# A change to a kernel

A Trainium2 kernel in raw Bass. Each change is traced through the code before it is run; then its result is given, and at the end why.

## The inputs

From the reference program:

~~~python
kernel_name = 'mk_metaformer_d1_conv_nhwc768_r4_41262d'
~~~

The reference program's inputs, by name, type and shape:

~~~text
x: float32 [4, 32, 32, 192]
L0_conv_Wq: float32 [192, 192]
L0_conv_bq: float32 [192]
L0_conv_Wk: float32 [192, 192]
L0_conv_bk: float32 [192]
L0_conv_Wv: float32 [192, 192]
L0_conv_bv: float32 [192]
L0_conv_Wp: float32 [192, 192]
L0_conv_bp: float32 [192]
L0_conv_rel_h: float32 [63, 16]
L0_conv_rel_w: float32 [63, 16]
L0_ffn_w1: float32 [768, 192]
L0_ffn_b1: float32 [768]
L0_ffn_alpha_w1: float32 [768]
L0_ffn_alpha_a1: float32 [192]
L0_ffn_w2: float32 [192, 768]
L0_ffn_b2: float32 [192]
L0_ffn_alpha_w2: float32 [192]
L0_ffn_alpha_a2: float32 [768]
~~~

## The kernel

This version passes the check below. Parts that the changes do not touch are left out, as marked.

~~~python
from contextlib import ExitStack
import concourse.bass as bass
from concourse import mybir
F32 = mybir.dt.float32
F16 = mybir.dt.float16
BF16 = mybir.dt.bfloat16
ALU = mybir.AluOpType
ACT = mybir.ActivationFunctionType
AX_X = mybir.AxisListType.X
P = 128
BATCH, GRID, C = 4, 32, 192
SEQ = GRID * GRID
TOKENS = BATCH * SEQ
NH = 12
HD = C // NH
QUAD = 4
# ... lines 17 to 21 left out
GROUP = 512
TILES = GROUP // P
GROUPS = TOKENS // GROUP
HID = 768
HT = HID // P
KT = SEQ // P
SLOT = 32
BLK = GRID // 2
MAGIC = 1.5 * 2.0 ** 23
QN, QP = -8.0, 7.0
def need(eng, sem, value):
    if not isinstance(value, int) or value > 0:
        eng.wait_ge(sem, value)
class Group:
    def __init__(self, it, s):
        self.it, self.s, self.n = it, s, it * 2 + s
        self.first = isinstance(it, int) and self.n == 0
        self.last = isinstance(it, int) and self.n == GROUPS - 1
    def after(self, k):
        return Group(self.it + (self.s + k) // 2, (self.s + k) % 2)
FIRST, LAST = Group(0, 0), Group(GROUPS // 2 - 1, 1)
def each_group(eng, emit):
    for s in range(2):
        emit(Group(0, s))
    with eng.Fori(1, GROUPS // 2 - 1) as it:
# ... lines 47 to 50 left out
class Phase:
# ... lines 52 to 60 left out
    def ps(self, name, shape, dt):
        return self.stack.enter_context(self.nc.psum_tensor(f"{self.name}_{name}", shape, dt))
# ... lines 63 to 76 left out
class Operands(Keep):
# ... lines 78 to 81 left out
    A_AT, B_AT, MAX_ROW = 4 * HD, 4 * HD + 2 * BLK, 4 * HD + 2 * BLK + 2 * (BLK - 1)
    N_LOADS = 4 + 4 + 1 + 2 * (4 + 5)
    assert MAX_ROW == P - 2
    def __init__(self, nc, stack, kept, qk_dram, v_dram, bias_dram):
        super().__init__(nc, stack, "op")
        self.qk_dram, self.v_dram, self.bias_dram = qk_dram, v_dram, bias_dram
        self.mix_q = [kept] + [self.sb(f"mix_q{i}", [P, self.VARIANTS, QUAD, SEQ], F16) for i in (1, 2)]
        self.mix_k = [self.sb(f"mix_k{i}", [P, QUAD, SEQ], F16) for i in range(3)]
        self.v_u = [self.sb(f"v_u{i}", [P, KT, QUAD, SLOT], F32) for i in range(3)]
        self.ident = self.sb("ident", [P, P], F32)
        self.sum_pick = self.sb("sum_pick", [P, QUAD], F32)
        self.consts, self.const_step, self.hot_out = self.sem("consts"), self.sem("const_step"), self.sem("hot_out")
        self.loaded = [self.sem(f"loaded{i}") for i in range(3)]
        early, late = (m[:, :, :, :].rearrange("p v j t -> p (v j t)") for m in self.mix_q[1:])
# ... lines 96 to 99 left out
        self.parts_area = late[:, 0:12 * GROUP]
        self.spare = late[:, 4 * tokens:].bitcast(F32)
        self.last_stored = self.sem("last_stored")
    def make_consts(self, pool, hot_a, hot_b, ones):
        consts, const_step, sum_pick = self.consts, self.const_step, self.sum_pick
        make_identity(pool, self.ident, const_step, consts)
        pool.memset(sum_pick[:, :], 0.0).then_inc(const_step, 1)
# ... lines 107 to 110 left out
        pool.affine_select(out=sum_pick[:, :], in_=sum_pick[:, :], compare_op=ALU.not_equal, fill=1.0, base=-HD,
# ... lines 112 to 115 left out
        for upper in (0, 2 * block):
            marks.append((hot_a, upper, block, cols))
            marks.append((hot_a, upper + block, block, rows))
            marks.append((hot_b, upper + block, block, cols))
        marks += [(hot_b, 2 * block, block, rows), (hot_b, 0, P, rows), (hot_b, P, P, rows)]
        for tile, at, n, pattern in marks:
            keys = tile[:, at:at + n].rearrange("p (r c) -> p r c", c=BLK)
# ... lines 123 to 125 left out
        for i in range(3):
            for part in range(2):
                for at, hot, n in ((self.A_AT + part * BLK, hot_a, BLK), (self.B_AT + part * (BLK - 1), hot_b, BLK - 1)):
                    pool.dma_start(self.mix_k[i][at:at + n, :, :], hot[0:n, :].unsqueeze(1).to_broadcast([n, QUAD, SEQ])).then_inc(self.hot_out, 16)
            pool.dma_start(self.mix_k[i][self.MAX_ROW:P, :, :], ones[:, :].unsqueeze(1).to_broadcast([2, QUAD, SEQ])).then_inc(self.hot_out, 16)
        pool.wait_ge(self.hot_out, 16 * 15)
        pool.nop().then_inc(consts, 1)
    def load_qkv(self, sp, image, i):
# ... lines 134 to 137 left out
        for r, part in enumerate((0, 0, 1, 1)):
            src = q_or_k(0, part).unsqueeze(1).to_broadcast([HD, self.VARIANTS, QUAD * SEQ])
            sp.dma_start(self.mix_q[i][r * HD:(r + 1) * HD, :, :, :].rearrange("p v j t -> p v (j t)"), src).then_inc(self.loaded[i], 16)
# ... lines 141 to 144 left out
    def load_bias(self, sp, u, i):
# ... lines 146 to 148 left out
        for part in range(2):
            for at, n, fill in ((self.A_AT + part * BLK, BLK, a_parts), (self.B_AT + part * (BLK - 1), BLK - 1, b_parts)):
                for variant, t, first in fill:
                    src = self.bias_dram[bass.ds(u, 1), part, t, first * QUAD:(first + n) * QUAD, :]
                    src = src.rearrange("u (r j) q -> (u r) (j q)", j=QUAD)
                    if fill is a_parts and variant == 3:
                        sp.dma_start(self.mix_q[i][at:at + n, 3:5, :, :].rearrange("p v j t -> p v (j t)"),
                                     src.unsqueeze(1).to_broadcast([n, 2, QUAD * SEQ])).then_inc(self.loaded[i], 16)
                        continue
                    sp.dma_start(self.mix_q[i][at:at + n, variant, :, :].rearrange("p j t -> p (j t)"), src).then_inc(self.loaded[i], 16)
class FfnInputs(Keep):
    N_PARAMS = 3 + NH
    def __init__(self, nc, stack, area, x, wp, bp, b1, b2, att_dram):
# ... lines 162 to 165 left out
        area, x_len, att_len = area[:, :, :, :].bitcast(F32).rearrange("p v j t -> p (v j t)"), TILES * C, NQUAD * GROUP
        self.x_in = [area[:, s * x_len:(s + 1) * x_len].rearrange("p (t c) -> p t c", c=C) for s in range(2)]
        self.att = [area[:, 2 * x_len + s * att_len:2 * x_len + (s + 1) * att_len].rearrange("p (g t) -> p g t", t=GROUP) for s in range(2)]
# ... lines 169 to 187 left out
class RelTables(Keep):
# ... lines 189 to 206 left out
    def make(self, dve):
        own, own2 = self.own, self.own2
        dve.wait_ge(self.mask_step, 2)
        dve.tensor_reduce(own[:, :], own2[:, :, :].rearrange("p a j -> p j a"), AX_X, ALU.add).then_inc(self.own_made, 1)
        dve.wait_ge(self.rel_in, 16 * 4)
        dve.wait_ge(self.own_made, 1)
        for t in range(2):
            for head in range(QUAD):
                dve.tensor_scalar(self.rel[t][:, :, head], self.rel_rows[t][:, :], own[:, head:head + 1], None, ALU.mult)
def phase_project(nc, x, wq, bq, wk, bk, wv, bv, tables, ops, qk_dram, v_dram):
    with Phase(nc, "pr") as ph:
        ident = ph.sb("ident", [P, P], F32)
# ... lines 219 to 227 left out
        x_t = [ph.sb(f"x_t{s}", [HALF, 2, GROUP], F32) for s in range(2)]
# ... lines 229 to 232 left out
        early = ops.mix_q[0][:, :, :, :].bitcast(F32).rearrange("p v j t -> p (v j t)")
        full = [early[:, s * 3 * GROUP:(s + 1) * 3 * GROUP].rearrange("p (c t) -> p c t", c=3) for s in range(2)]
        parts = [ops.parts_area[:, s * 6 * GROUP:(s + 1) * 6 * GROUP].rearrange("p (c h t) -> p c h t", c=3, h=2) for s in range(2)]
        v_st = [ph.sb(f"v_st{s}", [P, TILES, NH, SLOT], F32) for s in range(2)]
        t_ps = ph.ps("t_ps", [P, 2, GROUP], F32)
        qk_ps = [ph.ps(f"qk_ps{c}", [P, GROUP], F32) for c in range(3)]
        v_ps = ph.ps("v_ps", [P, TILES, 256], F32)
# ... lines 240 to 251 left out
        def _(sp):
# ... lines 253 to 258 left out
            for w, b, at in ((wq, bq, 0), (wk, bk, QC)):
                sp.dma_start(w_qk[:, :, 2, at:at + QC], w[:, P:C].rearrange("(h p) c -> p h c", h=2)).then_inc(weights_in, 16)
                sp.dma_start(b_qk[at:at + QC, 2:3], b[P:C].rearrange("(p o) -> p o", o=1)).then_inc(weights_in, 16)
# ... lines 262 to 266 left out
            def emit(g):
                if not (g.last or g.after(1).last):
                    sp.wait_ge(xn_done, g.n + 1)
                    load(g.after(2))
                image = g.it
                for c in range(3):
                    sp.wait_ge(hi_done, g.n * 3 + c + 1)
                    sp.wait_ge(lo_done, g.n * 3 + c + 1)
                    dst = qk_dram[bass.ds(image, 1), c, :, :, g.s * GROUP:(g.s + 1) * GROUP]
                    sp.dma_start(dst.rearrange("b h r t -> (b r) h t"), parts[g.s][:, c, :, :]).then_inc(stored[g.s], 16)
                    for half, quad in (((0, 0), (1, 1)), (), ((0, 2),))[c]:
                        for part in range(2):
                            sp.dma_start(ops.q_parts[quad][part * QC:(part + 1) * QC, bass.ds(image, 1), g.s * GROUP:(g.s + 1) * GROUP],
# ... lines 280 to 287 left out
        def _(pool):
            make_identity(pool, ident, zeroed, ident_made)
# ... lines 290 to 299 left out
            def emit(g):
                if not g.last:
                    inverse_std(g.after(1))
# ... lines 303 to 308 left out
        def _(dve):
            def normalise(g):
# ... lines 311 to 322 left out
                dve.tensor_tensor(r1, r0, r0, ALU.mult).then_inc(newton, 1)
                dve.wait_ge(newton, g.n * 3 + 1)
                dve.scalar_tensor_tensor(out=r2, in0=r1, scalar=-0.5, in1=var_eps[g.s][:, :], op0=ALU.mult, op1=ALU.mult).then_inc(newton, 1)
                dve.wait_ge(newton, g.n * 3 + 2)
                dve.scalar_tensor_tensor(out=r1, in0=r2, scalar=1.5, in1=r0, op0=ALU.add, op1=ALU.mult).then_inc(newton, 1)
                dve.wait_ge(newton, g.n * 3 + 3)
                need(dve, t_done, g.n - 1)
                for t in range(TILES):
                    last = dve.tensor_scalar(x_n[g.s][:, t, :], x_g[:, t, :], mv[:, t, 0:1], rs[:, 1, t:t + 1], ALU.subtract, ALU.mult)
# ... lines 332 to 341 left out
            def emit(g):
                if not g.last:
                    normalise(g.after(1))
                need(dve, lo_done, (g.n - 1) * 3)
                for c in range(3):
                    dve.wait_ge(qk_done, g.n * 3 + c + 1)
                    dve.tensor_scalar(full[g.s][:, c, :], qk_ps[c][:, :], b_qk[:, c:c + 1], s_qk[:, c:c + 1], ALU.add, ALU.mult).then_inc(f32_done, 1)
                dve.wait_ge(v_done, g.n + 1)
                need(dve, stored[g.s], g.it * (16 * per_group))
# ... lines 351 to 357 left out
        def _(act):
            def take_turned(g):
                act.wait_ge(t_done, g.n + 1)
                need(act, v_done, g.n - 1)
                act.activation(x_t[g.s][:, :, :], t_ps[0:HALF, :, :], ACT.Copy).then_inc(xt_ready, 1)
            take_turned(FIRST)
            def emit(g):
                need(act, stored[g.s], g.it * (16 * per_group))
                for c in range(3):
                    act.wait_ge(f32_done, g.n * 3 + c + 1)
                    act.activation(parts[g.s][:, c, 0, :], full[g.s][:, c, :], ACT.Copy).then_inc(hi_done, 1)
                    if c == 0 and not g.last:
                        take_turned(g.after(1))
            each_group(act, emit)
        @block.tensor
        def _(pe):
            def turn(g):
                pe.wait_ge(xn_done, g.n + 1)
                need(pe, xt_ready, g.n)
                for t in range(TILES):
                    for h in range(2):
                        last = pe.transpose(t_ps[0:HALF, h, t * P:(t + 1) * P], x_n[g.s][:, t, h * HALF:(h + 1) * HALF], ident[:, :])
# ... lines 380 to 383 left out
            def emit(g):
                pe.wait_ge(xt_ready, g.n + 1)
                for c in range(3):
                    need(pe, f32_done, (g.n - 1) * 3 + c + 1)
# ... lines 388 to 390 left out
                if not g.last:
                    turn(g.after(1))
                need(pe, v_out, g.n)
# ... lines 394 to 398 left out
def phase_rel_bias(nc, tables, bias_dram, ops, prepare):
    PER = 8
    RING = 3
    TURN_AFTER = 4
    with Phase(nc, "rb") as ph:
# ... lines 404 to 409 left out
        b_ps = [ph.ps(f"b_ps{i}", [P, PER, BATCH, GRID], F32) for i in range(RING)]
# ... lines 411 to 422 left out
        def _(pool):
            for c in range(2 * chunks):
                need(pool, tab_lo, c - 1)
# ... lines 426 to 434 left out
        @block.sync
        def _(sp):
            prep.load(sp)
            for i, (quad, t) in enumerate(work):
                sp.wait_ge(hi_done, (i + 1) * chunks)
                sp.wait_ge(lo_done, (i + 1) * chunks)
                for part in range(2):
                    dst = bias_dram.rearrange("(b g) h t r q -> g h t r b q", g=NQUAD)[quad, part, t]
                    sp.dma_start(dst, stage[i % 2][:, part, :, :]).then_inc(stored[i % 2], 16)
                if i == 3:
                    ops.load_qkv(sp, 0, 0)
                    sp.wait_ge(stored[1], 64)
                    sp.wait_ge(stored[0], 64)
                    ops.load_bias(sp, 0, 0)
            sp.wait_ge(stored[0], 32 * NQUAD)
        @block.tensor
        def _(pe):
            for i, (quad, t) in enumerate(work):
                q = q_parts[quad][:, :, :].rearrange("p b (R C r c) -> p b R C r c", R=2, C=2, r=BLK)
                for ch in range(chunks):
                    k = i * chunks + ch
                    if i < 2:
                        pe.wait_ge(tab_lo, k + 1)
                    need(pe, lo_done, k - RING + 1)
                    for j in range(PER):
                        at = ch * PER + j
                        rhs = q[:, :, at // BLK, :, at % BLK, :] if t == 0 else q[:, :, :, at // BLK, :, at % BLK]
                        for part in range(2):
                            last = pe.matmul(b_ps[k % RING][:, j, :, :], tab[t][:, part, GRID - 1 - at, :], rhs, start=(part == 0), stop=(part == 1))
                    last.then_inc(mm_done, 1)
                if i == TURN_AFTER:
                    prep.turn(pe, 0)
            prep.turn(pe, 1)
        def spots(i, t, ch):
            half, first = divmod(ch * PER, BLK)
            for other in range(2):
                places = []
                for part in range(2):
                    st = stage[i % 2][:, part, :, :].rearrange("p b (R C r c) -> p b R C r c", R=2, C=2, r=BLK)
                    if t == 0:
                        places.append(st[:, :, half, other, first:first + PER, :].rearrange("p b r c -> p r b c"))
                    else:
                        places.append(st[:, :, other, half, :, first:first + PER].rearrange("p b r c -> p c b r"))
                yield b_ps[(i * chunks + ch) % RING][:, :, :, other * BLK:(other + 1) * BLK], places[0], places[1]
        @block.scalar
        def _(act):
            for i, (quad, t) in enumerate(work):
                if i < 2:
                    for c in range(i * chunks, (i + 1) * chunks):
                        act.wait_ge(diff_done, c + 1)
                        act.activation(table_part(c, 0), diff[c % 2][:, :, :, :].rearrange("p a r h -> p a (r h)"), ACT.Copy).then_inc(tab_hi, 1)
                need(act, stored[i % 2], 32 * (i // 2))
                for ch in range(chunks):
                    k = i * chunks + ch
                    act.wait_ge(mm_done, k + 1)
                    for value, hi, lo in spots(i, t, ch):
                        last = act.activation(hi, value, ACT.Copy)
                    last.then_inc(hi_done, 1)
        @block.vector
        def _(dve):
            for i, (quad, t) in enumerate(work):
                if i < 2:
                    for c in range(i * chunks, (i + 1) * chunks):
                        dve.wait_ge(tab_hi, c + 1)
                        dve.tensor_tensor(table_part(c, 1), diff[c % 2][:, :, :, :].rearrange("p a r h -> p a (r h)"), table_part(c, 0),
                                          ALU.subtract).then_inc(tab_lo, 1)
                for ch in range(chunks):
                    k = i * chunks + ch
                    dve.wait_ge(hi_done, k + 1)
                    for value, hi, lo in spots(i, t, ch):
                        last = dve.tensor_tensor(lo, value, hi, ALU.subtract)
                    last.then_inc(lo_done, 1)
                if i == 0:
                    prep.scales(dve)
                if i == TURN_AFTER:
                    prep.finish(dve, 0)
            prep.finish(dve, 1)
def phase_attention(nc, ops, ffn_in, out_dram):
    STEPS = 2 * KT
    LAG = 2
# ... lines 515 to 520 stand in the diff
        consts, loaded, N_LOADS = ops.consts, ops.loaded, ops.N_LOADS
        probs = [ph.sb(f"probs{i}", [P, QUAD, GROUP], F32) for i in range(PRING)]
        piece_max = ph.sb("piece_max", [P, PIECES], F32)
        row_max = ph.sb("row_max", [P, QUAD * KT], F32)
        neg_max = ph.sb("neg_max", [QUAD * KT, 2, P], F16)
        o_sb = [ph.sb(f"o_sb{i}", [P, GROUP], F32) for i in range(2)]
        inv = ph.sb("inv", [P, TILES * QUAD], F32)
# ... lines 528 to 536 stand in the diff
        piece_done, reduced = ph.sem("piece_done"), ph.sem("reduced")
        max_done, max_turned, neg_hi, neg_done = (ph.sem(n) for n in ("max_done", "max_turned", "neg_hi", "neg_done"))
        o_out, sums_done, inv_done, wide_done, spread_done, norm_done = (
            ph.sem(n) for n in ("o_out", "sums_done", "inv_done", "wide_done", "spread_done", "norm_done"))
        o_stored = [ph.sem(f"o_stored{i}") for i in range(2)]
        block = ph.block()
        class Unit:
            def __init__(self, u, image, static):
                self.u, self.image, self.buf = u, image, static % 3
                self.quad = static % NQUAD
                self.turn = image
                self.first, self.last = isinstance(u, int) and u == 0, isinstance(u, int) and u == UNITS - 1
            def after(self, k):
                static = self.buf + k
                return Unit(self.u + k, self.image + static // 3, static)
        def each_unit(eng, emit):
            emit(Unit(0, 0, 0))
            with eng.Fori(0, 3) as r:
                for k in range(1, 4):
                    emit(Unit(r * 3 + k, r + k // 3, k))
            for u in (UNITS - 2, UNITS - 1):
# ... lines 558 to 569 stand in the diff
        @block.sync
        def _(sp):
            def load(unit):
                ops.load_qkv(sp, unit.image, unit.buf)
                ops.load_bias(sp, unit.u, unit.buf)
            def load_max(unit):
                sp.wait_ge(neg_done, unit.u + 1)
                mix = mix_q[unit.buf]
                for part in range(2):
                    sp.dma_start(mix[MAX_ROW + part:MAX_ROW + part + 1, 0, :, :].rearrange("o j (t p) -> o (j t) p", p=P),
                                 neg_max[:, part, :]).then_inc(max_loaded[unit.buf], 16)
                sp.wait_ge(max_loaded[unit.buf], (unit.turn + 1) * 32)
                sp.dma_start(mix[MAX_ROW:P, 1:ops.VARIANTS, :, :].rearrange("h v j t -> h v (j t)"),
                             mix[MAX_ROW:P, 0:1, :, :].rearrange("h v j t -> h v (j t)").to_broadcast([2, ops.VARIANTS - 1, QUAD * SEQ])
                             ).then_inc(max_spread[unit.buf], 16)
            def store(unit, half):
                sp.wait_ge(norm_done, unit.u * 2 + half + 1)
                dst = out_dram[bass.ds(unit.image * 2 + half, 1), :, unit.quad, :].rearrange("n p t -> (n p) t")
                sp.dma_start(dst, o_n[half][:, :]).then_inc(o_stored[half], 16)
            ops.load_qkv(sp, 0, 1)
            sp.wait_ge(ops.last_stored, 32 * NQUAD)
            ops.load_bias(sp, 1, 1)
            ffn_in.load_wp(sp)
            load_max(Unit(0, 0, 0))
            def emit(unit):
                if not (isinstance(unit.u, int) and unit.u + 2 >= UNITS):
                    need(sp, pv_done, unit.u * STEPS)
                    load(unit.after(2))
                if not unit.first:
                    store(unit.after(-1), 1)
                store(unit, 0)
                if not unit.last:
                    load_max(unit.after(1))
            each_unit(sp, emit)
            sp.wait_ge(o_stored[0], 16 * UNITS)
            sp.wait_ge(o_stored[1], 16 * (UNITS - 1))
            ffn_in.load_biases(sp)
            ffn_in.load(sp, FIRST)
            ffn_in.load(sp, FIRST.after(1))
            store(Unit(UNITS - 1, BATCH - 1, UNITS - 1), 1)
            for half in range(2):
                sp.wait_ge(o_stored[half], 16 * UNITS)
        @block.tensor
# ... lines 613 to 628 stand in the diff
                step = unit.u * STEPS + n
                if j % 2 == 0:
                    need(pe, exp_done, step * 2 + pair - 1)
                keys, queries = slice(kt * P, (kt + 1) * P), slice(half * GROUP, (half + 1) * GROUP)
                last = pe.matmul(s_ps[pair][:, j % 2, :], mix_k[unit.buf][:, j, keys], mix_q[unit.buf][:, ops.VARIANT_OF[kt], j, queries],
                                 start=True, stop=True)
                if j % 2 == 1:
                    last.then_inc(scores_done, 1)
            def weigh(unit, n):
                half, at = divmod(n, KT)
                kt = TILE_ORDER[at]
                step = unit.u * STEPS + n
                pe.wait_ge(exp_done, step * 2 + 2)
                if at == 0:
                    need(pe, o_out, unit.u * 2 + half)
                for j in range(QUAD):
                    last = pe.matmul(o_ps[j * SLOT:(j + 1) * SLOT, :], v_u[unit.buf][:, kt, j, :], probs[n % PRING][:, j, :],
                                     start=(at == 0), stop=(at == KT - 1), tile_position=(0, j * SLOT))
                last.then_inc(pv_done, 1)
# ... lines 648 to 662 stand in the diff
            first = Unit(0, 0, 0)
            pe.wait_ge(loaded[0], 16 * N_LOADS)
            for i in range(PIECES):
                piece(first, i)
            turn(first)
            def emit(unit):
                nxt = unit.after(1)
                pe.wait_ge(max_loaded[unit.buf], (unit.turn + 1) * 32)
                if not unit.last:
                    pe.wait_ge(loaded[nxt.buf], (nxt.turn + 1) * (16 * N_LOADS))
                for n in range(STEPS):
                    if n == 2:
# ... lines 675 to 688 stand in the diff
                            sums(owner, half)
                        if owner and n == SPREAD_AT[1 - half]:
                            spread(owner, half)
                    if n == TURN_AT and not unit.last:
                        turn(nxt)
            each_unit(pe, emit)
            last = Unit(UNITS - 1, BATCH - 1, UNITS - 1)
            for n in range(STEPS - LAG, STEPS):
                weigh(last, n)
            sums(last, 1)
            spread(last, 1)
        @block.scalar
        def _(act):
            def exps(unit, n):
                step = unit.u * STEPS + n
                need(act, pv_done, step - PRING + 1)
                for pair in range(2):
                    act.wait_ge(scores_done, step * 2 + pair + 1)
                    act.activation(probs[n % PRING][:, 2 * pair:2 * pair + 2, :], s_ps[pair][:, :, :], ACT.Exp).then_inc(exp_done, 1)
            def take_out(unit, half):
                act.wait_ge(pv_done, unit.u * STEPS + (half + 1) * KT)
                need(act, norm_done, unit.u * 2 + half - 1)
                act.activation(o_sb[half][:, :], o_ps[:, :], ACT.Copy).then_inc(o_out, 1)
            def emit(unit):
                for n in range(STEPS):
                    exps(unit, n)
                    if n == O_AT[0] and not unit.first:
                        take_out(unit.after(-1), 1)
                    if n == O_AT[1]:
                        take_out(unit, 0)
            each_unit(act, emit)
            take_out(Unit(UNITS - 1, BATCH - 1, UNITS - 1), 1)
        @block.vector
# ... lines 722 to 728 stand in the diff
                halves = piece_max[:, :].rearrange("p (r k) -> p r k", k=2)
                dve.tensor_tensor(row_max[:, :], halves[:, :, 0], halves[:, :, 1], ALU.max).then_inc(max_done, 1)
            def negate(unit):
                dve.wait_ge(max_turned, unit.u + 1)
# ... lines 733 to 753 stand in the diff
            join_max(first)
            negate(first)
            def emit(unit):
                nxt = unit.after(1)
                for n in range(STEPS):
                    if not unit.last:
                        for i in pieces(n):
                            reduce_piece(nxt, i)
                        if n == MAX_AT:
                            join_max(nxt)
                    for half, owner in ((1, None if unit.first else unit.after(-1)), (0, unit)):
                        if owner and n == SUMS_AT[1 - half]:
                            invert(owner, half)
                        if owner and n == SPREAD_AT[1 - half]:
                            normalise(owner, half)
                    if n == TURN_AT and not unit.last:
                        negate(nxt)
            each_unit(dve, emit)
            last = Unit(UNITS - 1, BATCH - 1, UNITS - 1)
            invert(last, 1)
            normalise(last, 1)
class Weights:
    def __init__(self, stack, nc, w1, aw1, aa1, w2, aw2, aw2_cols, aa2):
        def sb(name, shape, dt):
            return stack.enter_context(nc.sbuf_tensor(f"wt_{name}", shape, dt))
        self.dram = (w1, aw1, aa1, w2, aw2, aw2_cols, aa2)
        self.w1_t = sb("w1_t", [HALF, 2, HID], BF16)
        self.w2_t = sb("w2_t", [P, HT, C], BF16)
        self.s1 = sb("s1", [P, HT], F32)
        self.s2_row = sb("s2_row", [P, C], F32)
        self.step = sb("step", [P, 6], F32)
        self.bound = sb("bound", [P, 4], F32)
        self.inv_a1, self.inv_a2 = self.step[:, 4:5], self.step[:, 5:6]
    def __call__(self, ph, ops):
        self.aw1_sb, self.inv_w1 = ph.sb("aw1_sb", [P, HT], F32), ph.sb("inv_w1", [P, HT], F32)
        self.aw2_sb, self.inv_w2 = ph.sb("aw2_sb", [HALF, 2], F32), ph.sb("inv_w2", [HALF, 2], F32)
        self.aa1_row, self.aa2_row = ops.spare[:, 2 * HID:2 * HID + C], ph.sb("aa2_row", [P, HID], F32)
        self.w1_f, self.w2_f = ph.sb("w1_f", [P, HT, C], F32), ops.spare[0:HALF, 0:2 * HID].rearrange("p (h c) -> p h c", h=2)
        wide1, wide2 = (v[:, :, :, :].bitcast(BF16).rearrange("p k h e -> p (k h e)") for v in ops.v_u[1:])
        self.w1_q = wide1[:, 0:HT * C].rearrange("p (t c) -> p t c", c=C)
        self.w2_q = wide2[0:HALF, 0:2 * HID].rearrange("p (h c) -> p h c", h=2)
        self.ident = ph.sb("ident", [P, P], BF16)
        self.w_ps = ph.ps("w_ps", [P, 2, 2 * GROUP], BF16)
        self.zeroed, self.ident_made, self.params_in, self.chained, self.turned, self.copied = (
            ph.sem(n) for n in ("zeroed", "ident_made", "params_in", "chained", "turned", "copied"))
        self.scaled, self.stepped, self.quantised = ph.sem("scaled"), ph.sem("stepped"), ph.sem("quantised")
        self.links = 0
        return self
    def pool(self, pool):
        make_identity(pool, self.ident, self.zeroed, self.ident_made)
    def load(self, sp):
        w1, aw1, aa1, w2, aw2, aw2_cols, aa2 = self.dram
        for dst, src in ((self.w1_f[:, :, :], w1.rearrange("(t p) c -> p t c", p=P)), (self.w2_f[:, :, :], w2.rearrange("(h p) c -> p h c", h=2)),
                         (self.aw1_sb[:, :], aw1), (self.aw2_sb[:, :], aw2_cols), (self.s2_row[:, :], aw2.partition_broadcast(P)),
                         (self.aa1_row[:, :], aa1.partition_broadcast(P)), (self.aa2_row[:, :], aa2.partition_broadcast(P))):
            sp.dma_start(dst, src).then_inc(self.params_in, 16)
    def chain(self, dve, ins):
        ins.then_inc(self.chained, 1)
        self.links += 1
        dve.wait_ge(self.chained, self.links)
    def scales(self, dve):
        step, link = self.step, lambda ins: self.chain(dve, ins)
        dve.wait_ge(self.params_in, 16 * 7)
        dve.reciprocal(self.inv_w1[:, :], self.aw1_sb[:, :]).then_inc(self.scaled, 1)
        dve.reciprocal(self.inv_w2[:, :], self.aw2_sb[:, :]).then_inc(self.scaled, 1)
        link(dve.tensor_reduce(step[:, 0:1], self.aa1_row[:, :], AX_X, ALU.add))
        link(dve.tensor_reduce(step[:, 1:2], self.aa2_row[:, :], AX_X, ALU.add))
        link(dve.tensor_scalar(step[:, 2:3], step[:, 0:1], 1.0 / C, None, ALU.mult))
        link(dve.tensor_scalar(step[:, 3:4], step[:, 1:2], 1.0 / HID, None, ALU.mult))
        link(dve.reciprocal(step[:, 4:6], step[:, 2:4]))
        link(dve.tensor_scalar(self.s1[:, :], self.aw1_sb[:, :], step[:, 2:3], None, ALU.mult))
        link(dve.tensor_scalar(self.s2_row[:, :], self.s2_row[:, :], step[:, 3:4], None, ALU.mult))
        for at, edge, limit, op in ((0, 10.0, QP, ALU.min), (1, -10.0, QN, ALU.max)):
            link(dve.tensor_scalar(self.bound[:, at:at + 1], self.inv_a2, edge, MAGIC, ALU.mult, ALU.add))
            link(dve.tensor_scalar(self.bound[:, 2 + at:3 + at], self.bound[:, at:at + 1], MAGIC + limit, None, op))
    def quantise(self, pool):
        pool.wait_ge(self.scaled, 2)
        w1 = [(self.w1_f[:, i, :], self.w1_q[:, i, :], self.inv_w1[:, i:i + 1]) for i in range(HT)]
        w2 = [(self.w2_f[:, i, :], self.w2_q[:, i, :], self.inv_w2[:, i:i + 1]) for i in range(2)]
        steps = 0
        for work in (w1, w2):
            for src, dst, inv in work:
                pool.tensor_scalar(src, src, inv, MAGIC, ALU.mult, ALU.add).then_inc(self.stepped, 1)
            steps += len(work)
            pool.wait_ge(self.stepped, steps)
            for src, dst, inv in work:
# ... lines 840 to 842 left out
            for src, dst, inv in work:
                last = pool.tensor_scalar(dst, src, -MAGIC, None, ALU.add)
            last.then_inc(self.quantised, 1)
    def turn(self, pe, which):
        pe.wait_ge(self.quantised, which + 1)
        if which == 0:
            pe.wait_ge(self.ident_made, 1)
            for h in range(2):
                for t in range(HT):
                    last = pe.transpose(self.w_ps[0:HALF, h, t * P:(t + 1) * P], self.w1_q[:, t, h * HALF:(h + 1) * HALF], self.ident[:, :])
        else:
            pe.wait_ge(self.copied, 1)
            for t in range(HT):
                for h in range(2):
                    last = pe.transpose(self.w_ps[:, t // 3, t % 3 * 256 + h * HALF:t % 3 * 256 + (h + 1) * HALF],
                                        self.w2_q[:, h, t * P:(t + 1) * P], self.ident[0:HALF, 0:HALF])
        last.then_inc(self.turned, 1)
    def finish(self, dve, which):
        dve.wait_ge(self.turned, which + 1)
# ... lines 862 to 867 left out
def phase_ffn(nc, ffn_in, wt, out):
    with Phase(nc, "ff") as ph:
        wp_sb, bp_row, b2_row, b1_sb, x_in, att = ffn_in.wp_sb, ffn_in.bp_row, ffn_in.b2_row, ffn_in.b1_sb, ffn_in.x_in, ffn_in.att
        params_in, x_loaded, att_loaded, N_PARAMS = ffn_in.params_in, ffn_in.x_loaded, ffn_in.att_loaded, ffn_in.N_PARAMS
        ident = ph.sb("ident", [P, P], BF16)
# ... lines 873 to 884 left out
        y_t = [ph.sb(f"y_t{s}", [HALF, 2, GROUP], BF16) for s in range(2)]
        hid = ph.sb("hid", [P, HT, GROUP], F32)
        hid_r = ph.sb("hid_r", [P, HT, GROUP], F32)
        hid_q = [ph.sb(f"hid_q{s}", [P, HT, GROUP], BF16) for s in range(2)]
        ffn = [ph.sb(f"ffn{s}", [P, TILES, C], F32) for s in range(2)]
        res = [ph.sb(f"res{s}", [P, TILES, C], F32) for s in range(2)]
        p_ps = ph.ps("p_ps", [P, TILES, 256], F32)
        t_ps = ph.ps("t_ps", [P, 2, GROUP], BF16)
        h_ps = [ph.ps(f"h_ps{i}", [P, GROUP], F32) for i in range(3)]
        f_ps = ph.ps("f_ps", [P, TILES, 256], F32)
# ... lines 895 to 907 left out
        def _(sp):
# ... lines 909 to 911 left out
            def emit(g):
                if not (g.last or g.after(1).last):
                    sp.wait_ge(y_done, g.n + 1)
                    ffn_in.load(sp, g.after(2))
                if not (g.first or g.after(-1).first):
                    store(g.after(-2))
            each_group(sp, emit)
            store(LAST.after(-1))
# ... lines 920 to 923 left out
        def _(pool):
            make_identity(pool, ident, zeroed, ident_made)
# ... lines 926 to 939 left out
            def add_b2(g):
                pool.wait_ge(y_done, g.n + 1)
                need(pool, res_done, g.n - 1)
# ... lines 943 to 945 left out
            def stage_c(g):
                pool.wait_ge(scaled, g.n + 1)
                pool.wait_ge(yb_done, g.n + 1)
                need(pool, stored[g.s], g.it * 16)
# ... lines 950 to 952 left out
            add_bias(FIRST.after(1))
            inverse_std(FIRST.after(1))
            add_b2(FIRST)
            def emit(g):
                if not (g.last or g.after(1).last):
                    add_bias(g.after(2))
                    inverse_std(g.after(2))
                if not g.first:
                    stage_c(g.after(-1))
                if not g.last:
                    add_b2(g.after(1))
# ... lines 964 to 966 left out
        def _(dve):
            def residual(g):
# ... lines 969 to 971 left out
                need(dve, yb_done, g.n - 1)
# ... lines 973 to 982 left out
            def normalise(g):
# ... lines 984 to 986 left out
                dve.tensor_tensor(r1, r0, r0, ALU.mult).then_inc(newton, 1)
                dve.wait_ge(newton, g.n * 3 + 1)
                dve.scalar_tensor_tensor(out=r2, in0=r1, scalar=-0.5, in1=var_eps[g.s][:, :], op0=ALU.mult, op1=ALU.mult).then_inc(newton, 1)
                dve.wait_ge(newton, g.n * 3 + 2)
                dve.scalar_tensor_tensor(out=r1, in0=r2, scalar=1.5, in1=r0, op0=ALU.add, op1=ALU.mult).then_inc(newton, 1)
                dve.wait_ge(newton, g.n * 3 + 3)
                for t in range(TILES):
                    last = dve.tensor_scalar(y_n[:, t, :], y[g.s][:, t, :], mv[:, t, 0:1], rs[:, 1, t:t + 1], ALU.subtract, ALU.mult)
                last.then_inc(yn_done, 1)
                dve.wait_ge(yn_done, g.n + 1)
                dve.tensor_scalar(y_r[:, :, :], y_n[:, :, :], wt.inv_a1, MAGIC, ALU.mult, ALU.add).then_inc(yr_done, 1)
# ... lines 998 to 1000 left out
                need(dve, t_done, g.n - 1)
                dve.tensor_scalar(y_q[g.s][:, :, :], y_n[:, :, :], -MAGIC, None, ALU.add).then_inc(yq_done, 1)
            def stage_b(g, hf):
                part = slice(hf * half_h, (hf + 1) * half_h)
                if hf == 0:
                    need(dve, f_done, g.n - 1)
# ... lines 1007 to 1010 left out
            def stage_c(g):
                dve.wait_ge(f_done, g.n + 1)
                need(dve, res_done, g.n - 1)
                for t in range(TILES):
                    last = dve.tensor_tensor(ffn[g.s][:, t, :], f_ps[:, t, 0:C], wt.s2_row[:, :], ALU.mult)
# ... lines 1016 to 1019 left out
            residual(FIRST.after(1))
            def emit(g):
                if not g.last:
                    normalise(g.after(1))
                stage_b(g, 0)
                if not (g.last or g.after(1).last):
                    residual(g.after(2))
                stage_b(g, 1)
                if not g.first:
                    stage_c(g.after(-1))
# ... lines 1030 to 1032 left out
        def _(act):
            act.wait_ge(magic_made, 1)
            act.wait_ge(params_in, 16 * N_PARAMS)
            def emit(g):
                act.wait_ge(t_done, g.n + 1)
                need(act, h_done, (g.n - 1) * HT)
                act.activation(y_t[g.s][:, :, :], t_ps[0:HALF, :, :], ACT.Copy).then_inc(yt_ready, 1)
                need(act, round_done, g.n * 2)
# ... lines 1041 to 1043 left out
                need(act, hq_done, g.n * 2)
# ... lines 1045 to 1050 left out
        def _(pe):
            def project(g):
                pe.wait_ge(att_loaded[g.s], (g.it + 1) * 16)
                need(pe, y_done, g.n)
# ... lines 1055 to 1059 left out
            def hidden(g):
                pe.wait_ge(yq_done, g.n + 1)
                need(pe, yt_ready, g.n)
                for t in range(TILES):
                    for h in range(2):
                        last = pe.transpose(t_ps[0:HALF, h, t * P:(t + 1) * P], y_q[g.s][:, t, h * HALF:(h + 1) * HALF], ident[:, :])
                last.then_inc(t_done, 1)
                pe.wait_ge(yt_ready, g.n + 1)
                for t in range(HT):
                    need(pe, gelu_done, g.n * HT + t - 2)
# ... lines 1070 to 1072 left out
            def second(g):
                need(pe, scaled, g.n)
# ... lines 1075 to 1082 left out
            project(FIRST.after(1))
            def emit(g):
                hidden(g)
                if not (g.last or g.after(1).last):
                    project(g.after(2))
                if not g.first:
                    second(g.after(-1))
            each_group(pe, emit)
            second(LAST)
def build(nc, a, out):
    qk_dram = nc.dram_tensor("qk_parts", (BATCH, 3, 2, P, SEQ), F16).ap()
    v_dram = nc.dram_tensor("v_rows", (BATCH, P, KT, NH * SLOT), F32).ap()
    bias_dram = nc.dram_tensor("bias_parts", (UNITS, 2, 2, P, SEQ), F16).ap()
    att_dram = nc.dram_tensor("att", (GROUPS, P, NQUAD, GROUP), F32).ap()
# ... lines 1097 to 1108 left out
def kernel(**inputs):
# ... lines 1110 to 1115 left out
    for name, value in inputs.items():
# ... lines 1117 to 1129 left out
        for key, array in laid.items():
            array = _np.ascontiguousarray(array)
            arrays[f"in_{key}"] = array
            args[key] = nc.dram_tensor(f"in_{key}", array.shape, _mybir.dt.from_np(array.dtype), kind="ExternalInput").ap()
    out = nc.dram_tensor("out_0", (TOKENS, C), _mybir.dt.float32, kind="ExternalOutput").ap()
# ... lines 1135 to 1137 left out
~~~

## The check

Each version is built for the chip and then run in the instruction-level simulator with its race detector on. The run must end, and the outputs must be finite and agree with the reference within bounds. A version can fail by a data race, a semaphore race, a deadlock, NaN or inf, wrong values, a read of memory that it has not written, or a refusal by the build. The simulator fills memory that was never written with NaN and refuses most reads of bytes that still belong to an earlier tile.

## Change 1, to the kernel above

~~~diff
--- before.py
+++ after.py
@@ -515,6 +515,7 @@
     PRING = 4
     PIECES = QUAD * KT * 2
     PER_STEP = 5
+    RING = 3
     with Phase(nc, "at") as ph:
         mix_q, mix_k, v_u, ident, sum_pick = ops.mix_q, ops.mix_k, ops.v_u, ops.ident, ops.sum_pick
         MAX_ROW, TILE_ORDER = ops.MAX_ROW, ops.TILE_ORDER
@@ -528,9 +529,8 @@
         inv_wide = ph.sb("inv_wide", [P, TILES * QUAD, SLOT], F32)
         o_n = [ph.sb(f"o_n{i}", [P, GROUP], F32) for i in range(2)]
         s_ps = [ph.ps(f"s_ps{i}", [P, 2, GROUP], F32) for i in range(2)]
-        m_ps = [ph.ps(f"m_ps{i}", [P, GROUP], F32) for i in range(2)]
+        r_ps = [ph.ps(f"r_ps{i}", [P, GROUP], F32) for i in range(RING)]
         o_ps = ph.ps("o_ps", [P, GROUP], F32)
-        x_ps = ph.ps("x_ps", [P, GROUP], F32)
         max_loaded = [ph.sem(f"max_loaded{i}") for i in range(3)]
         max_spread = [ph.sem(f"max_spread{i}") for i in range(3)]
         scores_done, exp_done, pv_done = (ph.sem(n) for n in ("scores_done", "exp_done", "pv_done"))
@@ -558,12 +558,37 @@
                 emit(Unit(u, u // 3, u))
         def pieces(n):
             return range(min(n * PER_STEP, PIECES), min((n + 1) * PER_STEP, PIECES))
+        BEFORE, AFTER = (0, 1, 1, 2, 2), 4
         MAX_AT = -(-PIECES // PER_STEP)
         TURN_AT = MAX_AT + 1
         O_AT = (LAG - 1, KT + LAG - 1)
         SUMS_AT = (O_AT[0] + 1, O_AT[1] + 1)
         SPREAD_AT = (SUMS_AT[0] + 1, SUMS_AT[1] + 1)
         assert SPREAD_AT[0] < SUMS_AT[1] and SPREAD_AT[1] < TURN_AT < STEPS
+        bank_of, before_of, had = {}, {}, {}
+        free = list(range(RING))
+        def take(use):
+            bank_of[use] = free.pop(0)
+            before_of[use] = had.get(bank_of[use])
+            had[bank_of[use]] = use
+            return bank_of[use]
+        for n in range(STEPS):
+            for i in pieces(n):
+                free.append(take(("piece", i)))
+            for k in range(2):
+                if n == SUMS_AT[k]:
+                    take(("half", 1 - k))
+                if n == SPREAD_AT[k]:
+                    free.append(bank_of["half", 1 - k])
+        take(("maxima", 0))
+        def r_bank(kind, i):
+            return r_ps[bank_of[kind, i]]
+        def wait_bank(eng, kind, i, nxt):
+            before, i = before_of[kind, i] or (None, 0)
+            if before == "piece":
+                need(eng, reduced, nxt.u * PIECES + i + 1)
+            if before == "half":
+                need(eng, norm_done, nxt.u * 2 - 1 - i)
         @block.gpsimd
         def _(pool):
             ffn_in.clear(pool)
@@ -613,16 +638,15 @@
         def _(pe):
             def piece(unit, i):
                 j, qt, kh = i // (2 * KT), i // 2 % KT, i % 2
-                need(pe, reduced, unit.u * PIECES + i - 1)
+                wait_bank(pe, "piece", i, unit)
                 for variant, first, n in ops.SEGMENTS:
                     if first // GROUP == kh:
-                        last = pe.matmul(m_ps[i % 2][:, first % GROUP:first % GROUP + n], mix_q[unit.buf][0:MAX_ROW, variant, j, qt * P:(qt + 1) * P],
+                        last = pe.matmul(r_bank("piece", i)[:, first % GROUP:first % GROUP + n], mix_q[unit.buf][0:MAX_ROW, variant, j, qt * P:(qt + 1) * P],
                                          mix_k[unit.buf][0:MAX_ROW, j, first:first + n], start=True, stop=True)
                 last.then_inc(piece_done, 1)
             def turn(unit):
                 pe.wait_ge(max_done, unit.u + 1)
-                need(pe, norm_done, unit.u * 2 - 1)
-                pe.transpose(x_ps[0:QUAD * KT, 0:P], row_max[:, :], ident[:, :]).then_inc(max_turned, 1)
+                pe.transpose(r_bank("maxima", 0)[0:QUAD * KT, 0:P], row_max[:, :], ident[:, :]).then_inc(max_turned, 1)
             def scores(unit, n, j):
                 half, kt = n // KT, TILE_ORDER[n % KT]
                 pair = j // 2
@@ -648,15 +672,15 @@
             def sums(unit, half):
                 pe.wait_ge(o_out, unit.u * 2 + half + 1)
                 need(pe, norm_done, unit.u * 2 + half)
-                if half == 1 and not unit.last:
-                    pe.wait_ge(neg_done, unit.u + 2)
-                for t in range(TILES):
-                    last = pe.matmul(x_ps[:, t * QUAD:(t + 1) * QUAD], o_sb[half][:, t * P:(t + 1) * P], sum_pick[:, :], start=True, stop=True)
+                if not (unit.last or half == 1 and unit.after(1).last):
+                    wait_bank(pe, "half", half, unit.after(1 + half))
+                for t in range(TILES):
+                    last = pe.matmul(r_bank("half", half)[:, t * QUAD:(t + 1) * QUAD], o_sb[half][:, t * P:(t + 1) * P], sum_pick[:, :], start=True, stop=True)
                 last.then_inc(sums_done, 1)
             def spread(unit, half):
                 pe.wait_ge(wide_done, unit.u * 2 + half + 1)
                 for t in range(TILES):
-                    last = pe.transpose(x_ps[:, t * P:(t + 1) * P],
+                    last = pe.transpose(r_bank("half", half)[:, t * P:(t + 1) * P],
                                         inv_wide[:, t * QUAD:(t + 1) * QUAD, :].rearrange("p h r -> p (h r)"), ident[:, :])
                 last.then_inc(spread_done, 1)
             pe.wait_ge(consts, 3)
@@ -675,14 +699,16 @@
                         pe.wait_ge(max_spread[unit.buf], (unit.turn + 1) * 16)
                     todo = [] if unit.last else list(pieces(n))
                     for j in range(QUAD):
+                        for i in todo[BEFORE[j]:BEFORE[j + 1]]:
+                            piece(nxt, i)
                         scores(unit, n, j)
-                        for i in todo[j:j + 1]:
-                            piece(nxt, i)
+                    for i in todo[BEFORE[QUAD]:AFTER]:
+                        piece(nxt, i)
                     if n >= LAG:
                         weigh(unit, n - LAG)
                     elif not unit.first:
                         weigh(unit.after(-1), STEPS + n - LAG)
-                    for i in todo[QUAD:]:
+                    for i in todo[AFTER:]:
                         piece(nxt, i)
                     for half, owner in ((1, None if unit.first else unit.after(-1)), (0, unit)):
                         if owner and n == SUMS_AT[1 - half]:
@@ -722,7 +748,7 @@
         def _(dve):
             def reduce_piece(unit, i):
                 dve.wait_ge(piece_done, unit.u * PIECES + i + 1)
-                dve.tensor_reduce(piece_max[:, i:i + 1], m_ps[i % 2][:, :], AX_X, ALU.max).then_inc(reduced, 1)
+                dve.tensor_reduce(piece_max[:, i:i + 1], r_bank("piece", i)[:, :], AX_X, ALU.max).then_inc(reduced, 1)
             def join_max(unit):
                 dve.wait_ge(reduced, (unit.u + 1) * PIECES)
                 need(dve, max_turned, unit.u)
@@ -733,21 +759,21 @@
                 if not unit.first:
                     prev = unit.after(-1)
                     dve.wait_ge(max_loaded[prev.buf], (prev.turn + 1) * 32)
-                turned = x_ps[0:QUAD * KT, 0:P]
+                turned = r_bank("maxima", 0)[0:QUAD * KT, 0:P]
                 dve.tensor_scalar(neg_max[:, 0, :], turned, -1.0, None, ALU.mult).then_inc(neg_hi, 1)
                 dve.wait_ge(neg_hi, unit.u + 1)
                 dve.scalar_tensor_tensor(out=neg_max[:, 1, :], in0=turned, scalar=-1.0, in1=neg_max[:, 0, :],
                                          op0=ALU.mult, op1=ALU.subtract).then_inc(neg_done, 1)
             def invert(unit, half):
                 dve.wait_ge(sums_done, unit.u * 2 + half + 1)
-                dve.reciprocal(inv[:, :], x_ps[:, 0:TILES * QUAD]).then_inc(inv_done, 1)
+                dve.reciprocal(inv[:, :], r_bank("half", half)[:, 0:TILES * QUAD]).then_inc(inv_done, 1)
                 dve.wait_ge(inv_done, unit.u * 2 + half + 1)
                 need(dve, spread_done, unit.u * 2 + half)
                 dve.tensor_copy(inv_wide[:, :, :], inv[:, :].unsqueeze(2).to_broadcast([P, TILES * QUAD, SLOT])).then_inc(wide_done, 1)
             def normalise(unit, half):
                 dve.wait_ge(spread_done, unit.u * 2 + half + 1)
                 need(dve, o_stored[half], unit.u * 16)
-                dve.tensor_tensor(o_n[half][:, :], o_sb[half][:, :], x_ps[:, :], ALU.mult).then_inc(norm_done, 1)
+                dve.tensor_tensor(o_n[half][:, :], o_sb[half][:, :], r_bank("half", half)[:, :], ALU.mult).then_inc(norm_done, 1)
             first = Unit(0, 0, 0)
             for i in range(PIECES):
                 reduce_piece(first, i)
~~~

### Trace

1. The diff, hunk by hunk.
 - `RING = 3` is added to the attention phase.
 - `m_ps` (2 tiles) and `x_ps` (1) give way to `r_ps` (3 tiles of `[P, GROUP]` F32).
 - A build-time table (`bank_of`, `before_of`) assigns pieces, halves and `("maxima", 0)` to banks. `wait_bank` turns it into waits on `reduced` or `norm_done`.
 - `piece` waits through `wait_bank`. `turn` loses its `norm_done` wait.
 - `sums` loses its `neg_done` wait and gains `wait_bank`; `spread` writes the half's bank.
 - In the PE's `emit`, pieces move relative to `scores`.
 - The DVE's `reduce_piece`, `negate`, `invert` and `normalise` read `r_bank(...)`.

2. Space. The Trainium skill's PSUM page gives 8 banks of 2 KiB per partition. Each `s_ps` takes 4 KiB, so two take 4 banks; `r_ps` takes 3 and `o_ps` 1. The sum is 8, and it was 4 + 2 + 1 + 1 = 8 before. It fits.

3. Constants. PIECES = 4·8·2 = 64, STEPS = 16, MAX_AT = ceil(64/5) = 13, TURN_AT = 14, O_AT = (1, 9), SUMS_AT = (2, 10), SPREAD_AT = (3, 11). The assertion 3 < 10 and 11 < 14 < 16 holds.

4. The table by hand; `free` starts as [0, 1, 2].
 - n=0: p0..p4 in banks 0,1,2,0,1. p0, p1, p2 have no predecessor; p3 follows p0.
 - n=1: p5..p9 in 2,0,1,2,0. n=2: p10..p14 in 1,2,0,1,2, leaving [0,1,2]. Half 1 takes bank 0, predecessor p12.
 - n=3: p15..p19 in 1,2,1,2,1, so p15 follows p13 and p17 follows p15. Bank 0 is then appended: [2,1,0].
 - n=4: p20..p24 in 2,1,0,2,1. p22 follows half 1.
 - Rotation continues; n=10 gives p50..p54 in 2,1,0,2,1. Half 0 takes bank 0, predecessor p52.
 - n=11: p55..p59 in 2,1,2,1,2; bank 0 returns: [1,2,0].
 - n=12: p60..p63 in 1,2,0,1. p62 follows half 0. Maxima takes bank 2, predecessor p61.
 No pop meets an empty list, and no predecessor is ever "maxima".

5. Does the table's order match the PE's? In a step the pieces come as `todo[0:1]` before scores 0, `todo[1:2]` before scores 2, `todo[2:4]` before `weigh`, and `todo[4:]` after. All five are covered once, in ascending order. `sums` and `spread` follow them, as in the table. At n=12 `todo` has four entries and the last slice is empty. The maps agree.

6. Piece after piece. p3 waits `reduced >= nxt.u*64 + 1`, that is, p0's reduction. `reduce_piece` increments on the reducing instruction itself, in ascending order. At n=3, p17 waits for p15 (count 16). The DVE reduces p15 in its step 3, behind `invert` at n=2, which needs only `sums_done` from the PE's step 2. There is no cycle.

7. Piece after half. In `emit(U)`, nxt = U+1. p22 needs `norm_done >= 2(U+1)-1-1 = 2U`. `normalise(U-1, 1)` is the increment numbered (U-1)·2+2 = 2U, which matches. p62 needs 2U+1, the number of `normalise(U, 0)`, which matches. The final read of the half's bank is that very `normalise`, so both reads are over.

8. Can those waits hang? p22 stands at n=4 on the PE, and `normalise(U-1,1)` at n=3 on the DVE. That needs `spread_done` from the PE's n=3, already issued, and `o_stored[1] >= (U-1)*16`, from the store of U-2 that SP issues in `emit(U-1)`. p62 at n=12 likewise needs `normalise(U,0)` at n=11 and the store of U-1's half 0, issued one unit earlier. Both finish without a later PE instruction.

9. Where the half never ran. In the preamble nxt.u = 0, so p22 asks for -2 and p62 for -1, and `need` skips both. Is bank 0 then free? p22's real predecessor is p12, and p21 has already waited for p19, count 20, which covers p12. p62's is p52, and p61 has waited for p59, count 60. In `emit(Unit 0)`, p22 asks for 0 and is skipped; p21's wait covers it again. p62 asks for 1, from `normalise(0,0)`.

10. Wrap between units: p0, p1 and p2 wait for nothing. Banks 0 and 1 were last used by p62 and p63 of the earlier set. `turn` made the PE wait `max_done`, and `join_max` first waits `reduced >= (unit.u + 1) * PIECES`. So both are read. Bank 2 was last used by the maxima, read twice in `negate`. The PE's `emit(unit)` opens with `pe.wait_ge(max_loaded[unit.buf], (unit.turn + 1) * 32)`. Those DMAs follow `sp.wait_ge(neg_done, unit.u + 1)`, and `neg_done` sits on the second read, which itself follows `neg_hi`. p2 is ordered for the static and looped units alike.

11. Half after piece. `sums(owner, half)` uses `unit.after(1 + half)`. For half 1 the owner is U-1, so U+1; for half 0 the owner is U, so U+1. Both name the unit whose pieces are being made. The waits are `reduced` at 64·(U+1)+13 and +53. p12 and p52 were issued in the same step, before `sums`, and the DVE reduces them before `invert`. No cycle arises.

12. The tail. For `emit(11)` there are no pieces. Half 1 of unit 10 skips `wait_bank` because `unit.after(1).last`; bank 0 was last p62 of unit 11, reduced before `turn(11)`. Half 0 of unit 11 skips by `unit.last`; the kept `norm_done >= 22` covers half 1 of unit 10. The final `sums(last, 1)` waits `norm_done >= 23`. For units 9 and 10 the test behaves: owner 9's successor is 10, not last, and pieces for 11 exist in `emit(10)`. Symbolic units give `last` False, which is right, since their nxt is at most 10.

13. Removed waits. `turn` dropped `norm_done`: bank 2 is not a half's bank, and its predecessor p61 is covered by `max_done`. `sums` dropped `neg_done`: bank 0 is not the maxima's, and `max_loaded` at the head of `emit` already implied it. `row_max` stays guarded by `max_turned` in `join_max`, and `inv_wide` by `spread_done`.

14. Contents and bank collisions. Each piece is still written by its segments with `start=True` on disjoint columns, so the bits cleared over the bank do no harm. `invert` reads only the 16 columns that `sums` writes, and `negate` only the 32 by 128 block. `spread` fills the 512 columns after `wide_done`, hence after `invert` has read. The skill's PSUM page forbids two engines in one bank and quadrant at once; steps 6 to 13 show one user per bank at a time.

15. Earlier pieces and operands. p0 now precedes scores 0, but `loaded[nxt.buf]` is awaited before the step loop. Loads into buffer (U+2)%3 wait for `pv_done` of unit U-1, whose pieces are far older on the PE.

16. Forecast. No fault remains. The riskiest access is p2 of each unit writing bank 2 with no wait of its own; the `max_loaded` wait at the head of `emit` closes it. The version should pass.

Verdict before the run: it passes the check (chance of passing: 95 in 100).

### Result

The version passed the check.

## Why change 1 passed

A near version deadlocked:

~~~text
DeadlockException: Deadlock detected!
simulate(): machine quiescent with 50 timeline(s) still parked — deadlock:
  core 0 I-2030: parked on SemWait { wait: SyncWait { sync_type: semaphore, id: 175, ant_name: Some("at_norm_done"), wait_mode: sem_ge_imm, wait_value: Some(1), wait_reg: None }, receive_overhead_ns: 0 }
  core 0 I-2985: parked on SemWait { wait: SyncWait { sync_type: semaphore, id: 175, ant_name: Some("at_norm_done"), wait_mode: sem_ge_imm, wait_value: Some(1), wait_reg: None }, receive_overhead_ns: 29 }
  core 0 I-5898: parked on SemWait { wait: SyncWait { sync_type: semaphore, id: 161, ant_name: Some("at_scores_done"), wait_mode: sem_ge_
~~~

From that version to this one:

~~~diff
--- before.py
+++ after.py
@@ -566,17 +566,28 @@
         SPREAD_AT = (SUMS_AT[0] + 1, SUMS_AT[1] + 1)
         assert SPREAD_AT[0] < SUMS_AT[1] and SPREAD_AT[1] < TURN_AT < STEPS
-        USES = []
+        bank_of, before_of, had = {}, {}, {}
+        free = list(range(RING))
+        def take(use):
+            bank_of[use] = free.pop(0)
+            before_of[use] = had.get(bank_of[use])
+            had[bank_of[use]] = use
+            return bank_of[use]
         for n in range(STEPS):
-            USES += [("piece", i) for i in pieces(n)] + [("half", 1 - k) for k in range(2) if n == SUMS_AT[k]]
-        assert len(USES) % RING == 0
-        USES.append(("maxima", 0))
+            for i in pieces(n):
+                free.append(take(("piece", i)))
+            for k in range(2):
+                if n == SUMS_AT[k]:
+                    take(("half", 1 - k))
+                if n == SPREAD_AT[k]:
+                    free.append(bank_of["half", 1 - k])
+        take(("maxima", 0))
         def r_bank(kind, i):
-            return r_ps[USES.index((kind, i)) % RING]
+            return r_ps[bank_of[kind, i]]
         def wait_bank(eng, kind, i, nxt):
-            at = USES.index((kind, i)) - RING
-            if at >= 0 and USES[at][0] == "piece":
-                need(eng, reduced, nxt.u * PIECES + USES[at][1] + 1)
-            if at >= 0 and USES[at][0] == "half":
-                need(eng, norm_done, nxt.u * 2 - 1 - USES[at][1])
+            before, i = before_of[kind, i] or (None, 0)
+            if before == "piece":
+                need(eng, reduced, nxt.u * PIECES + i + 1)
+            if before == "half":
+                need(eng, norm_done, nxt.u * 2 - 1 - i)
         @block.gpsimd
         def _(pool):
~~~

The easiest place to break is a piece that reuses a half's bank. That bank stays occupied until `normalise`, which needs `spread`, and the PE issues `spread` itself at the end of step 3 or 11.

The near version rotated over `USES` modulo 3. Half 0 sat at index 56, so p57 at index 59 waited for `norm_done` >= 2·1 - 1 - 0 = 1 when unit 1's pieces were made. p57 belongs to n=11 and stands before `spread(owner, 0)` of that step in the PE's program. The PE therefore waited for an event that needed its own later instruction. The message prints `at_norm_done` parked at 1 twice: likely this PE wait and SP's `store` of unit 0, half 0. The `at_scores_done` wait is likely ACT, starved by the PE.

Here `take(("half", 1 - k))` removes the bank, and `free.append(bank_of["half", 1 - k])` returns it only after the pieces of step 3 or 11. The first reusers are p22 (n=4) and p62 (n=12), both behind `spread`.

The rule comes from the code: an engine executing a wait must not need its own later instruction to meet it. The message confirms the parked state.

The trace in hindsight. The forecast was right. Step 8 decided it: p22 and p62 come in the steps after `spread`, so their `norm_done` waits need no later PE instruction; step 4 supplies the table. 

Recounted: p22 follows half 1, p62 follows half 0, maxima takes bank 2 after p61, and the waits are 2U and 2U+1. The tail values 22 and 23 also hold.

Step 14's "disjoint columns" rests on `ops.SEGMENTS`, whose definition is left out. The pass settles for the simulator the doubts of steps 8, 9, 10 and 12 about hangs and unordered bank reuse; chip behaviour was not run.

To carry over. When PSUM banks are shared through a build-time rotation, check for each reuse that the release it waits for does not depend on an instruction the waiting engine issues later in its own program.
